# A change to a kernel

A Trainium2 kernel in Tile for eight cores. Each change is traced through the code before it is run; then its result is given, and at the end why.

## The inputs

From the reference program:

~~~python
kernel_name = 'mk_seq_postln_d1_jaxref_r4_942cfd'
~~~

The reference program's inputs, by name, type and shape, before any split over the cores:

~~~text
L0_attn_x: bfloat16 [4, 2048, 256]
L0_attn_sin: bfloat16 [1369, 16]
L0_attn_cos: bfloat16 [1369, 16]
L0_attn_w_qkv: bfloat16 [256, 768]
L0_attn_b_qkv: bfloat16 [768]
L0_attn_w_proj: bfloat16 [256, 256]
L0_attn_b_proj: bfloat16 [256]
L0_ffn_w_gate: bfloat16 [704, 256]
L0_ffn_w_up: bfloat16 [704, 256]
L0_ffn_w_down: bfloat16 [256, 704]
~~~

## The kernel

This version passes the check below.

~~~python
import concourse.bass as bass
import concourse.tile as tile
from concourse import mybir
from concourse.masks import make_identity
F32 = mybir.dt.float32
BF16 = mybir.dt.bfloat16
I32 = mybir.dt.int32
ALU = mybir.AluOpType
ACTF = mybir.ActivationFunctionType
AX = mybir.AxisListType
N_TOK, C, H, DH = 2048, 256, 16, 16
N_ROPE = 1369
PREFIX = N_TOK - N_ROPE
OWN = N_TOK // 2
INTER = 704
GROUP = [list(range(8))]
ALL = ("core_a", "core_b", "hbm")
def input_shard_spec():
    return {
        "L0_attn_x": (("core_a", "core_b"), None, None),
        "L0_ffn_w_gate": (ALL, None),
        "L0_ffn_w_up": (ALL, None),
        "L0_ffn_w_down": (ALL, None),
    }
def kernel(tc, ins, outs):
    nc = tc.nc
    x = ins["L0_attn_x"]
    cos, sin = ins["L0_attn_cos"], ins["L0_attn_sin"]
    w_qkv, b_qkv = ins["L0_attn_w_qkv"], ins["L0_attn_b_qkv"]
    w_proj, b_proj = ins["L0_attn_w_proj"], ins["L0_attn_b_proj"]
    w_gate, w_up, w_down = ins["L0_ffn_w_gate"], ins["L0_ffn_w_up"], ins["L0_ffn_w_down"]
    out = outs[0]
    V, S, G, T, SY = nc.vector, nc.scalar, nc.gpsimd, nc.tensor, nc.sync
    from contextlib import ExitStack
    with ExitStack() as es:
        pool = lambda **k: es.enter_context(tc.tile_pool(**k))
        cst = pool(name="cst", bufs=1)
        dram = pool(name="dram", bufs=1, space=bass.MemoryType.DRAM)
        wk = pool(name="wk", bufs=2)
        pP = pool(name="pP", bufs=14)
        psS = es.enter_context(tc.psum_pool(name="psS", bufs=3))
        psO = es.enter_context(tc.psum_pool(name="psO", bufs=1))
        psM = es.enter_context(tc.psum_pool(name="psM", bufs=1))
        pid = SY.partition_id()
        half = pid % 2
        vpid = V.partition_id()
        vhalf = vpid % 2
        csn = cst.tile([128, 2, 16, DH], BF16, name="csn")
        V.memset(csn[:, 0], 1.0)
        V.memset(csn[:, 1], 0.0)
        p0, j0 = PREFIX // 16, PREFIX % 16
        for i, src in ((0, cos), (1, sin)):
            S.dma_start(
                out=csn[p0 + 1 : 128, i],
                in_=src[16 - j0 : N_ROPE, :].rearrange("(p j) d -> p j d", j=16),
            )
            S.dma_start(out=csn[p0 : p0 + 1, i, j0:16, :], in_=src[0 : 16 - j0, :].unsqueeze(0))
        xn = cst.tile([128, 16, C], BF16, name="xn")
        xv = x[0, :, :].rearrange("(p j) c -> p j c", j=16)
        wqkv = cst.tile([128, 2, 3 * C], BF16, name="wqkv")
        wv_ = w_qkv[:, :].rearrange("(c p) n -> p c n", p=128)
        for q in range(4):
            hf = half if q < 2 else (1 - half)
            SY.dma_start(
                out=xn[:, q * 4 : q * 4 + 4, :],
                in_=xv[:, bass.ds(hf * 8 + (q % 2) * 4, 4), :],
            )
            if q == 0:
                S.dma_start(out=wqkv[:, :, 0 : 2 * C], in_=wv_[:, :, 0 : 2 * C])
        bqkv = cst.tile([1, 3 * C], BF16, name="bqkv")
        S.dma_start(out=bqkv[:], in_=b_qkv[:].unsqueeze(0))
        S.dma_start(out=wqkv[:, :, 2 * C : 3 * C], in_=wv_[:, :, 2 * C : 3 * C])
        bv_bc = cst.tile([128, C], BF16, name="bv_bc")
        SY.dma_start(out=bv_bc[:], in_=b_qkv[2 * C : 3 * C].partition_broadcast(128))
        bp_bc = cst.tile([128, C], BF16, name="bp_bc")
        SY.dma_start(out=bp_bc[:], in_=b_proj[:].partition_broadcast(128))
        wp = cst.tile([128, 2, C], BF16, name="wp")
        SY.dma_start(out=wp[:], in_=w_proj[:, :].rearrange("(c p) n -> p c n", p=128))
        wgu = cst.tile([88, 2, C], BF16, name="wgu")
        SY.dma_start(out=wgu[:, 0, :], in_=w_gate[:, :])
        SY.dma_start(out=wgu[:, 1, :], in_=w_up[:, :])
        wd = cst.tile([32, INTER], BF16, name="wd")
        SY.dma_start(out=wd[:], in_=w_down[:, :])
        es.enter_context(tc.manual_schedule(engines={
            mybir.EngineType.PE, mybir.EngineType.Activation, mybir.EngineType.DVE, mybir.EngineType.Pool}))
        ident = cst.tile([128, 128], BF16, name="ident")
        make_identity(nc, ident[:])
        identf = cst.tile([128, 128], F32, name="identf")
        one1 = cst.tile([1, 1], BF16, name="one1")
        G.memset(one1[:], 1.0)
        warm = cst.tile([1, 1], F32, name="warm")
        S.activation(warm[:], one1[:], ACTF.Exp)
        mhalf = cst.tile([128, 8], F32, name="mhalf")
        xT = [cst.tile([128, 2, 512], BF16, name=f"xT{i}") for i in range(4)]
        Tt = [cst.tile([128, 512], BF16, name=f"Tt{i}") for i in range(4)]
        KT = [[cst.tile([128, 512], BF16, name=f"KT{h}_{i}") for i in range(4)] for h in range(4)]
        QT = [[cst.tile([128, 512], BF16, name=f"QT{h}_{i}") for i in range(2)] for h in range(4)]
        vA = [cst.tile([128, 4, H, 32], BF16, name=f"vA{i}") for i in range(4)]
        tn = [cst.tile([128, 4, 4, 2, DH], BF16, name=f"tn{i}") for i in range(4)]
        bx = cst.tile([128, 8, C], F32, name="bx")
        bias_row = cst.tile([1, 2, H, 32], BF16, name="bias_row")
        wQK = [cst.tile([128, 2, H, 32], BF16, name=f"wqk{i}") for i in range(2)]
        bqk = cst.tile([128, 8], F32, name="bqk")
        def spread(eng, dst, src):
            eng.tensor_copy(dst[..., 0:16], src)
            eng.tensor_scalar(out=dst[..., 16:24], in0=src[..., 8:16], scalar1=-1.0, scalar2=0.0, op0=ALU.mult, op1=ALU.add)
            eng.tensor_copy(dst[..., 24:32], src[..., 0:8])
        for i in range(2):
            b_ = bqkv[:, i * C : (i + 1) * C].rearrange("p (h d) -> p h d", d=DH)
            d_ = bias_row[:, i]
            G.tensor_copy(d_[:, :, 0:16], b_)
            G.tensor_scalar(out=d_[:, :, 16:24], in0=b_[:, :, 8:16], scalar1=-1.0, scalar2=0.0, op0=ALU.mult, op1=ALU.add)
            G.tensor_copy(d_[:, :, 24:32], b_[:, :, 0:8])
        G.tensor_copy(identf[:], ident[:])
        G.memset(mhalf[:], -0.5)
        for k in range(4):
            G.memset(vA[k][:, :, :, 16:32], 0.0)
            G.memset(vA[k][:, :, :, 16:17], 1.0)
        def w_prep(i):
            for c in range(2):
                src = wqkv[:, c, i * C : (i + 1) * C].rearrange("p (h d) -> p h d", d=DH)
                d_ = wQK[i][:, c]
                V.tensor_copy(d_[:, :, 0:16], src)
                V.tensor_scalar(out=d_[:, :, 16:24], in0=src[:, :, 8:16], scalar1=-1.0, scalar2=None, op0=ALU.mult)
                V.tensor_copy(d_[:, :, 24:32], src[:, :, 0:8])
        dup = cst.tile([128, 4, 2, DH], BF16, name="dup")
        idv = ident[:].rearrange("p (g e d) -> p g e d", g=4, e=2)
        for e in range(2):
            V.tensor_tensor(out=dup[:, :, e, :], in0=idv[:, :, 0, :], in1=idv[:, :, 1, :], op=ALU.add)
        def psum(slot, shape, dt, name):
            if slot == "S":
                return psS.tile(shape, dt, name=name, tag="S")
            return psM.tile(shape, dt, name=name, tag="M")
        def tn_build(pc):
            hf = vhalf if pc < 2 else (1 - vhalf)
            for i in range(2):
                V.tensor_copy(
                    tn[pc][:, :, :, i, :],
                    csn[:, i, bass.ds(hf * 8 + (pc % 2) * 4, 4), :].unsqueeze(2).to_broadcast([128, 4, 4, DH]),
                )
        def do_T(pc, eng, slot="S"):
            ps = psum(slot, [128, 4, 128], BF16, "tps")
            for j in range(4):
                T.transpose(ps[:, j, :], tn[pc][:, j].rearrange("p g i d -> p (g i d)"), ident[:])
            f = S.copy if eng == "S" else V.tensor_copy
            f(Tt[pc][:], ps[:].rearrange("p j t -> p (j t)"))
        def do_xT(pc, eng, slot="S"):
            ps = psum(slot, [128, 2, 4, 128], BF16, "xps")
            for j in range(4):
                for c in range(2):
                    T.transpose(ps[:, c, j, :], xn[:, pc * 4 + j, c * 128 : c * 128 + 128], ident[:])
            f = S.copy if eng == "S" else V.tensor_copy
            f(xT[pc][:], ps[:].rearrange("p c j t -> p c (j t)"))
        def qk_mm(i, hg, pc, slot):
            ps = psum(slot, [128, 512], F32, "qkps")
            for c in range(2):
                T.matmul(
                    ps[:], lhsT=wQK[i][:, c, hg * 4 : hg * 4 + 4, :].rearrange("p h e -> p (h e)"),
                    rhs=xT[pc][:, c, :], start=(c == 0), stop=(c == 1),
                )
            return ps
        def do_K(hg, pc, slot="M"):
            ps = qk_mm(1, hg, pc, slot)
            V.scalar_tensor_tensor(
                out=KT[hg][pc][:], in0=ps[:], scalar=bqk[:, 4 + hg : 5 + hg], in1=Tt[pc][:], op0=ALU.add, op1=ALU.mult
            )
        def gen_Q(hg, pc, slot="M", eng="V"):
            yield ("M", 0.6)
            ps = qk_mm(0, hg, pc, slot)
            qq = wk.tile([128, 512], BF16, name="qq", tag="qq")
            V.scalar_tensor_tensor(
                out=qq[:], in0=ps[:], scalar=bqk[:, hg : hg + 1], in1=Tt[pc][:], op0=ALU.add, op1=ALU.mult
            )
            yield ("M", 0.6)
            ps2 = psum(slot, [128, 512], F32, "qdps")
            T.matmul(ps2[:], lhsT=dup[:].rearrange("p g e d -> p (g e d)"), rhs=qq[:], start=True, stop=True)
            (S.copy if eng == "S" else V.tensor_copy)(QT[hg][pc][:], ps2[:])
        def do_TX(pc):
            ps = psS.tile([128, 2, 1024], BF16, name="txps", tag="S")
            for j in range(4):
                T.transpose(ps[:, 0, j * 128 : j * 128 + 128], tn[pc][:, j].rearrange("p g i d -> p (g i d)"), ident[:])
            for j in range(4):
                for c in range(2):
                    o = (c * 4 + j) * 128
                    T.transpose(ps[:, 1, o : o + 128], xn[:, pc * 4 + j, c * 128 : c * 128 + 128], ident[:])
            V.tensor_copy(Tt[pc][:], ps[:, 0, 0:512])
            V.tensor_copy(xT[pc][:], ps[:, 1].rearrange("p (c t) -> p c t", c=2))
        def do_V4(pc):
            ps = psS.tile([128, 4, C], F32, name="vps", tag="S")
            for j in range(4):
                for c in range(2):
                    T.matmul(
                        ps[:, j], lhsT=xT[pc][:, c, j * 128 : j * 128 + 128],
                        rhs=wqkv[:, c, 2 * C : 3 * C], start=(c == 0), stop=(c == 1),
                    )
            V.tensor_tensor(
                out=vA[pc][:, :, :, 0:16], in0=ps[:].rearrange("p j (h d) -> p j h d", d=DH),
                in1=bv_bc[:].rearrange("p (h d) -> p h d", d=DH).unsqueeze(1).to_broadcast([128, 4, H, DH]), op=ALU.add,
            )
        us = lambda n: (70 + n) / 960.0 + 0.13
        def gen_quant(src, dst, P, nb, tg, half_scale=False):
            n = nb * 16
            yield ("D", us(n) + 0.4)
            am = wk.tile([P, nb], F32, name="am" + tg, tag="am" + tg)
            sc = wk.tile([P, nb], F32, name="sc" + tg, tag="sc" + tg)
            rc = wk.tile([P, nb], F32, name="rc" + tg, tag="rc" + tg)
            v = wk.tile([P, nb, 16], F32, name="v" + tg, tag="v" + tg)
            m = wk.tile([P, nb, 16], F32, name="m" + tg, tag="m" + tg)
            bc = lambda t: t[:].unsqueeze(2).to_broadcast([P, nb, 16])
            V.tensor_reduce(out=am[:], in_=src, axis=AX.X, op=ALU.max, apply_absolute_value=True)
            V.tensor_scalar(out=sc[:], in0=am[:], scalar1=(1.0 / 6.0) * (1 + 4e-7), scalar2=1e-12, op0=ALU.mult, op1=ALU.max)
            V.reciprocal(rc[:], sc[:])
            yield ("D", us(n))
            V.tensor_tensor(out=v[:], in0=src, in1=bc(rc), op=ALU.mult)
            yield ("D", us(n / 2))
            V.tensor_scalar(out=m[:].bitcast(I32), in0=v[:].bitcast(I32), scalar1=0x7F800000, scalar2=None, op0=ALU.bitwise_and)
            yield ("D", us(n / 2))
            V.tensor_scalar(out=m[:], in0=m[:], scalar1=1.0, scalar2=1.5 * 2.0**22, op0=ALU.max, op1=ALU.mult)
            yield ("D", us(n))
            V.tensor_tensor(out=v[:], in0=v[:], in1=m[:], op=ALU.add)
            yield ("D", us(n))
            V.tensor_tensor(out=v[:], in0=v[:], in1=m[:], op=ALU.subtract)
            if half_scale:
                V.tensor_scalar(out=sc[:], in0=sc[:], scalar1=0.5, scalar2=None, op0=ALU.mult)
            yield ("D", us(n))
            V.tensor_tensor(out=dst, in0=v[:], in1=bc(sc), op=ALU.mult)
        blk = lambda ap: ap.rearrange("p (b e) -> p b e", e=16)
        mine = cst.tile([128, 544], BF16, name="mine")
        every = cst.tile([128, 8, 544], BF16, name="every")
        DB = [(0, 128), (128, 256), (256, 352), (352, 480), (480, 608), (608, 704)]
        def gen_weights():
            gq = cst.tile([88, 2, C], BF16, name="gq")
            dq = cst.tile([32, INTER], BF16, name="dq")
            for i in range(2):
                yield from gen_quant(blk(wgu[:, i, :]), blk(gq[:, i, :]), 88, 16, "x", half_scale=(i == 1))
            yield from gen_quant(blk(wd[:]), blk(dq[:]), 32, 44, "h")
            yield ("M", 0.7)
            ps = psM.tile([128, 544], BF16, name="wps", tag="M")
            for i in range(2):
                for c in range(2):
                    T.transpose(ps[:, (i * 2 + c) * 88 : (i * 2 + c + 1) * 88], gq[:, i, c * 128 : c * 128 + 128], ident[0:88, 0:88])
            for c, (a, b) in enumerate(DB):
                T.transpose(ps[0 : b - a, 352 + c * 32 : 384 + c * 32], dq[:, a:b], ident[0:32, 0:32])
            V.memset(mine[96:128, :], 0.0)
            V.tensor_copy(mine[:, 0:352], ps[:, 0:352])
            for c, (a, b) in enumerate(DB):
                V.tensor_copy(mine[0 : b - a, 352 + c * 32 : 384 + c * 32], ps[0 : b - a, 352 + c * 32 : 384 + c * 32])
            with tc.collective(replica_groups=GROUP, shared_outs=[every[:]], sems=1) as cc:
                (recv,) = cc.sems
                cc.remote_dma_broadcast_einops(every[:], mine[:], remote_sem=recv, repeat="R p f -> S p R f")
                cc.wait_inc(recv, 16, acquire=[every[:]])
        CH = [(0, 256), (256, 256), (512, 256), (768, 128), (896, 128)]
        order = [(ci, hg) for hg in range(4) for ci in (0, 1)] + [(ci, hg) for ci in (2, 3, 4) for hg in range(4)]
        steps = []
        for n, (ci, hg) in enumerate(order):
            q0, Q = CH[ci]
            KS = 512 // Q
            for ktg in range(16 // KS):
                for pr in range(2):
                    steps.append((ci, q0, Q, hg, ktg * KS, KS, pr))
        NP = len(steps) // 2
        oT = psO.tile([128, 2, 256], F32, name="oT", tag="O")
        sts, Ps, ops, onat = {}, {}, {}, {}
        def emit_S(i):
            if i >= len(steps):
                return
            ci, q0, Q, hg, kt0, KS, pr = steps[i]
            for b in act + list(bg):
                if isinstance(b, Bg) and b.key in ((hg, "K"), (hg, "Q", q0 // 512)):
                    b.run()
            s = psS.tile([128, 2, 512], F32, name="sT", tag="S")
            qc = q0 % 512
            for k in range(KS):
                for gi in range(2):
                    r = 32 * (2 * pr + gi)
                    kt = kt0 + k
                    T.matmul(
                        s[:, gi, k * Q : (k + 1) * Q],
                        lhsT=KT[hg][kt // 4][r : r + 32, (kt % 4) * 128 : (kt % 4) * 128 + 128],
                        rhs=QT[hg][q0 // 512][r : r + 32, qc : qc + Q], start=True, stop=True,
                    )
            sts[i] = s
        def emit_E(i):
            p = pP.tile([128, 2, 512], BF16, name="pT", tag="P")
            S.activation(p[:], sts.pop(i)[:], ACTF.Exp, scale=0.25)
            Ps[i] = p
        def emit_PV(g):
            ci, q0, Q, hg, kt0, KS, _ = steps[2 * g]
            if kt0 == 0:
                ops[ci, hg] = oT[:, order.index((ci, hg)) % 2]
            o = ops[ci, hg]
            for k in range(KS):
                for pr in range(2):
                    p = Ps[2 * g + pr]
                    for gi in range(2):
                        h4 = 2 * pr + gi
                        kt = kt0 + k
                        T.matmul(
                            o[32 * h4 : 32 * h4 + 32, 0:Q], lhsT=vA[kt // 4][:, kt % 4, hg * 4 + h4, :],
                            rhs=p[:, gi, k * Q : (k + 1) * Q], start=(kt == 0), stop=(kt == 15),
                        )
            del Ps[2 * g], Ps[2 * g + 1]
            return kt0 + KS == 16
        def gen_finish_hg(ci, hg):
            q0, Q = CH[ci]
            nt = Q // 128
            o = ops.pop((ci, hg))
            if hg == 0:
                onat[ci] = wk.tile([128, nt, C], BF16, name="onat", tag="onat", bufs=4)
            yield ("D", us(Q))
            osb = wk.tile([128, Q], F32, name="osb", tag="osb")
            V.tensor_copy(osb[:], o[:, 0:Q])
            yield ("M", 0.5)
            ps = psM.tile([128, nt, 4, 32], F32, name="onps", tag="M")
            for t in range(nt):
                T.transpose(ps[:, t].rearrange("p g e -> p (g e)"), osb[:, t * 128 : t * 128 + 128], identf[:])
            rc = wk.tile([128, nt, 4], F32, name="rcl", tag="rcl")
            V.reciprocal(rc[:], ps[:, :, :, 16])
            V.tensor_tensor(
                out=onat[ci][:, :, hg * 64 : hg * 64 + 64].rearrange("p t (g d) -> p t g d", d=DH),
                in0=ps[:, :, :, 0:16], in1=rc[:].unsqueeze(3).to_broadcast([128, nt, 4, DH]), op=ALU.mult,
            )
        obs, left = {}, {}
        def gen_ln(src, dst, tg):
            yield ("D", us(256) + 0.3)
            st6 = wk.tile([128, 6], F32, name="st6" + tg, tag="st6" + tg)
            mv = wk.tile([128, 2], F32, name="mv" + tg, tag="mv" + tg)
            rs = wk.tile([128, 1], F32, name="rs" + tg, tag="rs" + tg)
            V.bn_stats(st6[:], src)
            V.bn_aggr(mv[:], st6[:])
            V.tensor_scalar(out=rs[:], in0=mv[:, 1:2], scalar1=1e-5, scalar2=None, op0=ALU.add)
            G.tensor_tensor(out=rs[:], in0=rs[:], in1=mhalf[:, 0:1], op=ALU.pow)
            yield ("L", 0.9)
            yield ("D", us(256))
            V.tensor_scalar(out=dst, in0=src, scalar1=mv[:, 0:1], scalar2=rs[:], op0=ALU.subtract, op1=ALU.mult)
        def send_out(ci):
            q0, Q = CH[ci]
            nt, j = Q // 128, q0 // 128
            every_o = wk.tile([128, 8, nt, C], BF16, name="every_o", tag="every_o")
            with tc.collective(replica_groups=GROUP, shared_outs=[every_o[:]], sems=1) as cc:
                (recv,) = cc.sems
                cc.remote_dma_broadcast_einops(
                    every_o[:].rearrange("p r t c -> p r (t c)"), obs[ci][:].rearrange("p t c -> p (t c)"),
                    remote_sem=recv, repeat="R p f -> S p R f",
                )
                cc.wait_inc(recv, 16, acquire=[every_o[:]])
            dst = out[:, :, :].rearrange("b (p h j) c -> p b h j c", h=2, p=128)
            last = ci == len(CH) - 1
            for r in range(8):
                e = S if last and r % 2 else SY
                e.dma_start(out=dst[:, r // 2, r % 2, j : j + nt, :], in_=every_o[:, r])
        def gen_ffn(ci, t, later):
            q0, Q = CH[ci]
            nt, j = Q // 128, q0 // 128 + t
            if t == 0:
                obs[ci] = wk.tile([128, nt, C], BF16, name="ob", tag="ob", bufs=3)
                left[ci] = nt
            yield ("M", us(256))
            on = onat[ci]
            ps = psM.tile([128, 2, 128], BF16, name="otps", tag="M")
            for c in range(2):
                T.transpose(ps[:, c, :], on[:, t, c * 128 : c * 128 + 128], ident[:])
            oTb = wk.tile([128, 2, 128], BF16, name="oTb", tag="oTb")
            V.tensor_copy(oTb[:], ps[:])
            yield ("M", us(256))
            yp = psM.tile([128, C], F32, name="yp", tag="M")
            for c in range(2):
                T.matmul(yp[:], lhsT=oTb[:, c, :], rhs=wp[:, c, :], start=(c == 0), stop=(c == 1))
            y = wk.tile([128, C], F32, name="y", tag="y")
            V.tensor_tensor(out=y[:], in0=yp[:], in1=bx[:, j, :], op=ALU.add)
            x1 = wk.tile([128, C], F32, name="x1", tag="x1")
            yield from gen_ln(y[:], x1[:], "a")
            xq = wk.tile([128, C], BF16, name="xq", tag="xq")
            yield from gen_quant(blk(x1[:]), blk(xq[:]), 128, 16, "x")
            yield ("M", us(256))
            ps = psM.tile([128, 2, 128], BF16, name="xqps", tag="M")
            for c in range(2):
                T.transpose(ps[:, c, :], xq[:, c * 128 : c * 128 + 128], ident[:])
            xqT = wk.tile([128, 2, 128], BF16, name="xqT", tag="xqT")
            V.tensor_copy(xqT[:], ps[:])
            h = wk.tile([128, INTER], F32, name="h", tag="h")
            for s in range(2):
                yield ("G", 2 * us(352))
                gu = psS.tile([128, 2, 512], F32, name="gu", tag="S")
                for i in range(2):
                    for c in range(2):
                        o = (i * 2 + c) * 88
                        T.matmul(
                            gu[:, i, 0:352], lhsT=xqT[:, c, :], rhs=every[:, 4 * s : 4 * s + 4, o : o + 88],
                            start=(c == 0), stop=(c == 1),
                        )
                def fin(gu=gu, s=s):
                    th = wk.tile([128, 352], F32, name="th", tag="th")
                    S.activation(th[:], gu[:, 0, 0:352], ACTF.Tanh, scale=0.5)
                    def rest():
                        V.scalar_tensor_tensor(
                            out=th[:], in0=th[:], scalar=1.0, in1=gu[:, 0, 0:352], op0=ALU.add, op1=ALU.mult
                        )
                        V.tensor_tensor(out=h[:, s * 352 : s * 352 + 352], in0=th[:], in1=gu[:, 1, 0:352], op=ALU.mult)
                    return rest
                later(fin)
            yield ("W", 0)
            hq = wk.tile([128, INTER], BF16, name="hq", tag="hq")
            yield from gen_quant(blk(h[:]), blk(hq[:]), 128, 44, "h")
            yield ("M", us(704))
            ps = psM.tile([128, 6, 128], BF16, name="hqps", tag="M")
            for c, (a, b) in enumerate(DB):
                T.transpose(ps[0 : b - a, c, :], hq[:, a:b], ident[:])
            hqT = wk.tile([128, 6, 128], BF16, name="hqT", tag="hqT")
            for c in (0, 3):
                V.tensor_copy(hqT[:, c : c + 2, :], ps[:, c : c + 2, :])
                V.tensor_copy(hqT[0:96, c + 2, :], ps[0:96, c + 2, :])
            yield ("M", us(256))
            y2 = psM.tile([128, C], F32, name="y2", tag="M")
            for c, (a, b) in enumerate(DB):
                T.matmul(
                    y2[:].rearrange("p (r n) -> p r n", r=8), lhsT=hqT[0 : b - a, c, :],
                    rhs=every[0 : b - a, :, 352 + c * 32 : 384 + c * 32], start=(c == 0), stop=(c == 5),
                )
            z = wk.tile([128, C], F32, name="z", tag="z")
            V.tensor_tensor(out=z[:], in0=y2[:], in1=x1[:], op=ALU.add)
            yield from gen_ln(z[:], obs[ci][:, t], "b")
            left[ci] -= 1
            if left[ci] == 0:
                send_out(ci)
        from collections import deque
        bg = deque()
        pri, act = [], []
        class Bg:
            def __init__(self, make, key=None):
                self.key = key
                self.wait = 0
                self.ready = 0.0
                self.gen = make(self)
                self.step()
            def step(self):
                self.next = next(self.gen, None)
            def run(self):
                while self.next:
                    self.step()
        tn_build(0)
        w_prep(1)
        w_prep(0)
        do_T(0, "S")
        do_xT(0, "V")
        bps = psM.tile([128, 8], F32, name="bps", tag="M")
        for i in range(2):
            for hg in range(4):
                T.matmul(
                    bps[:, i * 4 + hg : i * 4 + hg + 1],
                    lhsT=bias_row[:, i, hg * 4 : hg * 4 + 4, :].rearrange("p h e -> p (h e)"),
                    rhs=one1[:], start=True, stop=True,
                )
        V.tensor_copy(bqk[:], bps[:])
        gq0 = Bg(lambda b: gen_Q(0, 0, "S", "S"))
        gq0.step()
        do_K(0, 0, "S")
        gq0.run()
        emit_S(0)
        tn_build(1)
        do_TX(1)
        emit_S(1)
        emit_S(2)
        do_K(0, 1, "M")
        early = {
            0: [(1.8, lambda: (tn_build(2), do_TX(2)))], 1: [(0.75, lambda: do_K(0, 2))],
            2: [(1.8, lambda: (tn_build(3), do_TX(3)))], 3: [(0.75, lambda: do_K(0, 3)), (1.2, lambda: do_V4(0))],
            5: [(1.2, lambda: do_V4(1))], 7: [(1.2, lambda: do_V4(2))], 9: [(1.2, lambda: do_V4(3))],
        }
        def gen_K(hg):
            for pc in range(4):
                yield ("M", us(512))
                do_K(hg, pc)
        def gen_misc():
            yield ("D", 0)
            for j in range(8):
                G.tensor_tensor(out=bx[:, j, :], in0=xn[:, j, :], in1=bp_bc[:], op=ALU.add)
        gperiod = 0
        todo_T = deque()
        def later_for(b):
            def later(fn):
                b.wait += 1
                def f():
                    rest = fn()
                    def r():
                        rest()
                        b.ready = clk["dve"] + 0.15
                        b.wait -= 1
                    return r
                todo_T.append((gperiod + 2, f))
            return later
        for hg in range(1, 4):
            bg.append(Bg(lambda b, hg=hg: gen_Q(hg, 0), (hg, "Q", 0)))
            bg.append(Bg(lambda b, hg=hg: gen_K(hg), (hg, "K")))
        bg.append(lambda b: gen_misc())
        bg.append(lambda b: gen_weights())
        for hg in range(4):
            bg.append(Bg(lambda b, hg=hg: gen_Q(hg, 1), (hg, "Q", 1)))
        def on_pv(g):
            ci, q0, Q, hg, _, _, _ = steps[2 * g]
            pri.append(Bg(lambda b: gen_finish_hg(ci, hg)))
            if hg == 3:
                for t in range(Q // 128):
                    bg.append((lambda b, t=t: gen_ffn(ci, t, later_for(b)), pri[-1]))
        LAG = 4
        pv_next = 0
        clk = {"act": 0.0, "dve": 0.0, "m": 0.0}
        def spend(b, cost, at):
            clk["dve"] = max(clk["dve"], at) + cost
            b.ready = clk["dve"]
        def background(g, mmax, now, end, lim):
            while len(act) < 2 and bg:
                e = bg[0]
                if isinstance(e, tuple):
                    if e[1].next:
                        break
                    e = e[0]
                bg.popleft()
                act.append(e if isinstance(e, Bg) else Bg(e))
            for b in pri + act:
                while b.next and b.next[0] in "DLW":
                    kind, cost = b.next
                    if kind == "W":
                        if b.wait:
                            break
                    elif kind == "L":
                        b.ready += cost
                    else:
                        at = max(clk["dve"], now)
                        if b.ready > at + 0.3 or at > lim:
                            break
                        spend(b, cost, max(at, b.ready))
                    b.step()
            m_used = g_used = 0
            for b in pri + act:
                while b.next and b.next[0] in "MG" and b.ready + 0.15 <= end:
                    kind, cost = b.next
                    if kind == "M":
                        if m_used >= mmax or clk["m"] > end or clk["dve"] > end + 0.7:
                            break
                        m_used += 1
                        spend(b, cost, end + 0.4)
                        clk["m"] = b.ready
                    else:
                        if g_used or g + 2 >= NP:
                            break
                        g_used += 1
                    b.step()
            pri[:] = [b for b in pri if b.next]
            act[:] = [b for b in act if b.next]
        for g in range(NP):
            gperiod = g
            now = clk["act"]
            emit_E(2 * g)
            fins = []
            while todo_T and todo_T[0][0] <= g:
                fins.append(todo_T.popleft()[1]())
                clk["act"] += 0.344
            emit_E(2 * g + 1)
            end = clk["act"] = clk["act"] + 1.81
            emit_S(2 * g + 3)
            emit_S(2 * g + 4)
            lag = LAG if g < NP - 12 else max(1, LAG - (g - (NP - 12)) // 3)
            while pv_next <= g - lag:
                if emit_PV(pv_next):
                    on_pv(pv_next)
                pv_next += 1
            for cost, fn in early.pop(g, []):
                fn()
                clk["dve"] = max(clk["dve"], end) + cost
            background(g, 2 if g < 8 else 1, now, end, now + 0.9 if fins else end - 0.2)
            for fn in fins:
                clk["dve"] = max(clk["dve"], now + 1.5) + 2 * us(352)
                fn()
        while pv_next < NP:
            if emit_PV(pv_next):
                on_pv(pv_next)
            pv_next += 1
        while todo_T:
            todo_T.popleft()[1]()()
        while pri or act or bg:
            gperiod = 0
            for b in pri + act:
                b.ready = 0
            clk = {"act": 0.0, "dve": 0.0, "m": 0.0}
            background(-10, 3, 1e6, 1e6, 1e9)
            fins = []
            while todo_T:
                fins.append(todo_T.popleft()[1]())
            for fn in fins:
                fn()
~~~

## The check

Each version is built for the chip and then run in the instruction-level simulator with its race detector on. The run must end, and the outputs must be finite and agree with the reference within bounds. A version can fail by a data race, a semaphore race, a deadlock, NaN or inf, wrong values, a read of memory that it has not written, or a refusal by the build. The simulator fills memory that was never written with NaN and refuses most reads of bytes that still belong to an earlier tile. Tile gives a tile its slot at its first write; tiles of one tag take their slots in the order in which the code first writes them, while other ready work may be reordered; a deadlock over slots is found when the kernel is built. The race detector takes semaphore waits and drains, with what follows from them, as order. Queue order serves between TensorE's matmuls and transposes, except in the row-tile case below; on another engine it does not order a compute instruction's write after an earlier compute instruction's read, whatever the distance. It also counts as data races, when nothing orders them, two engines on one PSUM bank and 32-partition quadrant, reads included; two matmuls from different row tiles of one tiling mode into one bank and quadrant; and two Pool instructions in which different Q7 cores both read or both write the same 16 partitions, the cores being counted from each operand's start partition. A wait on an engine's compute instruction covers its earlier compute instructions. Most reads of SBUF or PSUM bytes last written under another tensor's name are refused, padding included.

## Change 1, to the kernel above

~~~diff
--- before.py
+++ after.py
@@ -36,7 +36,7 @@
         pool = lambda **k: es.enter_context(tc.tile_pool(**k))
         cst = pool(name="cst", bufs=1)
         dram = pool(name="dram", bufs=1, space=bass.MemoryType.DRAM)
-        wk = pool(name="wk", bufs=2)
+        wk = pool(name="wk", bufs=3)
         pP = pool(name="pP", bufs=14)
         psS = es.enter_context(tc.psum_pool(name="psS", bufs=3))
         psO = es.enter_context(tc.psum_pool(name="psO", bufs=1))
@@ -160,20 +160,23 @@
                 )
             return ps
         def do_K(hg, pc, slot="M"):
-            ps = qk_mm(1, hg, pc, slot)
+            k_evac(hg, pc, qk_mm(1, hg, pc, slot))
+        def k_evac(hg, pc, ps):
             V.scalar_tensor_tensor(
                 out=KT[hg][pc][:], in0=ps[:], scalar=bqk[:, 4 + hg : 5 + hg], in1=Tt[pc][:], op0=ALU.add, op1=ALU.mult
             )
         def gen_Q(hg, pc, slot="M", eng="V"):
-            yield ("M", 0.6)
+            yield ("M", 0)
             ps = qk_mm(0, hg, pc, slot)
+            yield ("E", us(512))
             qq = wk.tile([128, 512], BF16, name="qq", tag="qq")
             V.scalar_tensor_tensor(
                 out=qq[:], in0=ps[:], scalar=bqk[:, hg : hg + 1], in1=Tt[pc][:], op0=ALU.add, op1=ALU.mult
             )
-            yield ("M", 0.6)
+            yield ("M", 0)
             ps2 = psum(slot, [128, 512], F32, "qdps")
             T.matmul(ps2[:], lhsT=dup[:].rearrange("p g e d -> p (g e d)"), rhs=qq[:], start=True, stop=True)
+            yield ("E", us(512))
             (S.copy if eng == "S" else V.tensor_copy)(QT[hg][pc][:], ps2[:])
         def do_TX(pc):
             ps = psS.tile([128, 2, 1024], BF16, name="txps", tag="S")
@@ -198,32 +201,32 @@
                 in1=bv_bc[:].rearrange("p (h d) -> p h d", d=DH).unsqueeze(1).to_broadcast([128, 4, H, DH]), op=ALU.add,
             )
         us = lambda n: (70 + n) / 960.0 + 0.13
-        def gen_quant(src, dst, P, nb, tg, half_scale=False):
+        def gen_quant(src, dst, P, nb, tg, half_scale=False, over=False):
             n = nb * 16
             yield ("D", us(n) + 0.4)
             am = wk.tile([P, nb], F32, name="am" + tg, tag="am" + tg)
             sc = wk.tile([P, nb], F32, name="sc" + tg, tag="sc" + tg)
             rc = wk.tile([P, nb], F32, name="rc" + tg, tag="rc" + tg)
-            v = wk.tile([P, nb, 16], F32, name="v" + tg, tag="v" + tg)
+            v = src if over else wk.tile([P, nb, 16], F32, name="v" + tg, tag="v" + tg)[:]
             m = wk.tile([P, nb, 16], F32, name="m" + tg, tag="m" + tg)
             bc = lambda t: t[:].unsqueeze(2).to_broadcast([P, nb, 16])
             V.tensor_reduce(out=am[:], in_=src, axis=AX.X, op=ALU.max, apply_absolute_value=True)
             V.tensor_scalar(out=sc[:], in0=am[:], scalar1=(1.0 / 6.0) * (1 + 4e-7), scalar2=1e-12, op0=ALU.mult, op1=ALU.max)
             V.reciprocal(rc[:], sc[:])
             yield ("D", us(n))
-            V.tensor_tensor(out=v[:], in0=src, in1=bc(rc), op=ALU.mult)
+            V.tensor_tensor(out=v, in0=src, in1=bc(rc), op=ALU.mult)
             yield ("D", us(n / 2))
-            V.tensor_scalar(out=m[:].bitcast(I32), in0=v[:].bitcast(I32), scalar1=0x7F800000, scalar2=None, op0=ALU.bitwise_and)
+            V.tensor_scalar(out=m[:].bitcast(I32), in0=v.bitcast(I32), scalar1=0x7F800000, scalar2=None, op0=ALU.bitwise_and)
             yield ("D", us(n / 2))
             V.tensor_scalar(out=m[:], in0=m[:], scalar1=1.0, scalar2=1.5 * 2.0**22, op0=ALU.max, op1=ALU.mult)
             yield ("D", us(n))
-            V.tensor_tensor(out=v[:], in0=v[:], in1=m[:], op=ALU.add)
+            V.tensor_tensor(out=v, in0=v, in1=m[:], op=ALU.add)
             yield ("D", us(n))
-            V.tensor_tensor(out=v[:], in0=v[:], in1=m[:], op=ALU.subtract)
+            V.tensor_tensor(out=v, in0=v, in1=m[:], op=ALU.subtract)
             if half_scale:
                 V.tensor_scalar(out=sc[:], in0=sc[:], scalar1=0.5, scalar2=None, op0=ALU.mult)
             yield ("D", us(n))
-            V.tensor_tensor(out=dst, in0=v[:], in1=bc(sc), op=ALU.mult)
+            V.tensor_tensor(out=dst, in0=v, in1=bc(sc), op=ALU.mult)
         blk = lambda ap: ap.rearrange("p (b e) -> p b e", e=16)
         mine = cst.tile([128, 544], BF16, name="mine")
         every = cst.tile([128, 8, 544], BF16, name="every")
@@ -233,14 +236,17 @@
             dq = cst.tile([32, INTER], BF16, name="dq")
             for i in range(2):
                 yield from gen_quant(blk(wgu[:, i, :]), blk(gq[:, i, :]), 88, 16, "x", half_scale=(i == 1))
-            yield from gen_quant(blk(wd[:]), blk(dq[:]), 32, 44, "h")
-            yield ("M", 0.7)
+            wdf = wk.tile([32, INTER], F32, name="h", tag="h")
+            G.tensor_copy(wdf[:], wd[:])
+            yield from gen_quant(blk(wdf[:]), blk(dq[:]), 32, 44, "h", over=True)
+            yield ("M", 0)
             ps = psM.tile([128, 544], BF16, name="wps", tag="M")
             for i in range(2):
                 for c in range(2):
                     T.transpose(ps[:, (i * 2 + c) * 88 : (i * 2 + c + 1) * 88], gq[:, i, c * 128 : c * 128 + 128], ident[0:88, 0:88])
             for c, (a, b) in enumerate(DB):
                 T.transpose(ps[0 : b - a, 352 + c * 32 : 384 + c * 32], dq[:, a:b], ident[0:32, 0:32])
+            yield ("E", 1.2)
             V.memset(mine[96:128, :], 0.0)
             V.tensor_copy(mine[:, 0:352], ps[:, 0:352])
             for c, (a, b) in enumerate(DB):
@@ -266,7 +272,8 @@
                 return
             ci, q0, Q, hg, kt0, KS, pr = steps[i]
             for b in act + list(bg):
-                if isinstance(b, Bg) and b.key in ((hg, "K"), (hg, "Q", q0 // 512)):
+                if isinstance(b, Bg) and b.next and b.key in ((hg, "K"), (hg, "Q", q0 // 512)):
+                    flush_m()
                     b.run()
             s = psS.tile([128, 2, 512], F32, name="sT", tag="S")
             qc = q0 % 512
@@ -310,10 +317,11 @@
             yield ("D", us(Q))
             osb = wk.tile([128, Q], F32, name="osb", tag="osb")
             V.tensor_copy(osb[:], o[:, 0:Q])
-            yield ("M", 0.5)
+            yield ("M", 0)
             ps = psM.tile([128, nt, 4, 32], F32, name="onps", tag="M")
             for t in range(nt):
                 T.transpose(ps[:, t].rearrange("p g e -> p (g e)"), osb[:, t * 128 : t * 128 + 128], identf[:])
+            yield ("E", 0.5)
             rc = wk.tile([128, nt, 4], F32, name="rcl", tag="rcl")
             V.reciprocal(rc[:], ps[:, :, :, 16])
             V.tensor_tensor(
@@ -336,7 +344,7 @@
         def send_out(ci):
             q0, Q = CH[ci]
             nt, j = Q // 128, q0 // 128
-            every_o = wk.tile([128, 8, nt, C], BF16, name="every_o", tag="every_o")
+            every_o = wk.tile([128, 8, nt, C], BF16, name="every_o", tag="every_o", bufs=2)
             with tc.collective(replica_groups=GROUP, shared_outs=[every_o[:]], sems=1) as cc:
                 (recv,) = cc.sems
                 cc.remote_dma_broadcast_einops(
@@ -355,27 +363,30 @@
             if t == 0:
                 obs[ci] = wk.tile([128, nt, C], BF16, name="ob", tag="ob", bufs=3)
                 left[ci] = nt
-            yield ("M", us(256))
+            yield ("M", 0)
             on = onat[ci]
             ps = psM.tile([128, 2, 128], BF16, name="otps", tag="M")
             for c in range(2):
                 T.transpose(ps[:, c, :], on[:, t, c * 128 : c * 128 + 128], ident[:])
+            yield ("E", us(128))
             oTb = wk.tile([128, 2, 128], BF16, name="oTb", tag="oTb")
             V.tensor_copy(oTb[:], ps[:])
-            yield ("M", us(256))
+            yield ("M", 0)
             yp = psM.tile([128, C], F32, name="yp", tag="M")
             for c in range(2):
                 T.matmul(yp[:], lhsT=oTb[:, c, :], rhs=wp[:, c, :], start=(c == 0), stop=(c == 1))
+            yield ("E", us(256))
             y = wk.tile([128, C], F32, name="y", tag="y")
             V.tensor_tensor(out=y[:], in0=yp[:], in1=bx[:, j, :], op=ALU.add)
             x1 = wk.tile([128, C], F32, name="x1", tag="x1")
             yield from gen_ln(y[:], x1[:], "a")
             xq = wk.tile([128, C], BF16, name="xq", tag="xq")
             yield from gen_quant(blk(x1[:]), blk(xq[:]), 128, 16, "x")
-            yield ("M", us(256))
+            yield ("M", 0)
             ps = psM.tile([128, 2, 128], BF16, name="xqps", tag="M")
             for c in range(2):
                 T.transpose(ps[:, c, :], xq[:, c * 128 : c * 128 + 128], ident[:])
+            yield ("E", us(128))
             xqT = wk.tile([128, 2, 128], BF16, name="xqT", tag="xqT")
             V.tensor_copy(xqT[:], ps[:])
             h = wk.tile([128, INTER], F32, name="h", tag="h")
@@ -401,29 +412,32 @@
                 later(fin)
             yield ("W", 0)
             hq = wk.tile([128, INTER], BF16, name="hq", tag="hq")
-            yield from gen_quant(blk(h[:]), blk(hq[:]), 128, 44, "h")
-            yield ("M", us(704))
+            yield from gen_quant(blk(h[:]), blk(hq[:]), 128, 44, "h", over=True)
+            yield ("M", 0)
             ps = psM.tile([128, 6, 128], BF16, name="hqps", tag="M")
             for c, (a, b) in enumerate(DB):
                 T.transpose(ps[0 : b - a, c, :], hq[:, a:b], ident[:])
+            yield ("E", us(384))
             hqT = wk.tile([128, 6, 128], BF16, name="hqT", tag="hqT")
             for c in (0, 3):
                 V.tensor_copy(hqT[:, c : c + 2, :], ps[:, c : c + 2, :])
                 V.tensor_copy(hqT[0:96, c + 2, :], ps[0:96, c + 2, :])
-            yield ("M", us(256))
+            yield ("M", 0)
             y2 = psM.tile([128, C], F32, name="y2", tag="M")
             for c, (a, b) in enumerate(DB):
                 T.matmul(
                     y2[:].rearrange("p (r n) -> p r n", r=8), lhsT=hqT[0 : b - a, c, :],
                     rhs=every[0 : b - a, :, 352 + c * 32 : 384 + c * 32], start=(c == 0), stop=(c == 5),
                 )
-            z = wk.tile([128, C], F32, name="z", tag="z")
+            yield ("E", us(256))
+            z = wk.tile([128, C], F32, name="z", tag="y")
             V.tensor_tensor(out=z[:], in0=y2[:], in1=x1[:], op=ALU.add)
             yield from gen_ln(z[:], obs[ci][:, t], "b")
             left[ci] -= 1
             if left[ci] == 0:
                 send_out(ci)
         from collections import deque
+        clk = {"act": 0.0, "dve": 0.0, "m": 0.0}
         bg = deque()
         pri, act = [], []
         class Bg:
@@ -438,6 +452,11 @@
             def run(self):
                 while self.next:
                     self.step()
+        def flush_m():
+            for b in pri + act:
+                if b.next and b.next[0] == "E":
+                    b.step()
+            clk["m"] = 0.0
         tn_build(0)
         w_prep(1)
         w_prep(0)
@@ -454,6 +473,7 @@
         V.tensor_copy(bqk[:], bps[:])
         gq0 = Bg(lambda b: gen_Q(0, 0, "S", "S"))
         gq0.step()
+        gq0.step()
         do_K(0, 0, "S")
         gq0.run()
         emit_S(0)
@@ -469,8 +489,10 @@
         }
         def gen_K(hg):
             for pc in range(4):
-                yield ("M", us(512))
-                do_K(hg, pc)
+                yield ("M", 0)
+                ps = qk_mm(1, hg, pc, "M")
+                yield ("E", us(512))
+                k_evac(hg, pc, ps)
         def gen_misc():
             yield ("D", 0)
             for j in range(8):
@@ -504,12 +526,11 @@
                     bg.append((lambda b, t=t: gen_ffn(ci, t, later_for(b)), pri[-1]))
         LAG = 4
         pv_next = 0
-        clk = {"act": 0.0, "dve": 0.0, "m": 0.0}
         def spend(b, cost, at):
             clk["dve"] = max(clk["dve"], at) + cost
             b.ready = clk["dve"]
-        def background(g, mmax, now, end, lim):
-            while len(act) < 2 and bg:
+        def background(g, now, end, lim):
+            while len(act) < 3 and bg:
                 e = bg[0]
                 if isinstance(e, tuple):
                     if e[1].next:
@@ -518,7 +539,7 @@
                 bg.popleft()
                 act.append(e if isinstance(e, Bg) else Bg(e))
             for b in pri + act:
-                while b.next and b.next[0] in "DLW":
+                while b.next and b.next[0] in "DELW":
                     kind, cost = b.next
                     if kind == "W":
                         if b.wait:
@@ -527,20 +548,21 @@
                         b.ready += cost
                     else:
                         at = max(clk["dve"], now)
-                        if b.ready > at + 0.3 or at > lim:
+                        if b.ready > at + 0.2 or at > lim:
                             break
                         spend(b, cost, max(at, b.ready))
+                        if kind == "E":
+                            clk["m"] = b.ready
                     b.step()
-            m_used = g_used = 0
+            g_used = 0
             for b in pri + act:
                 while b.next and b.next[0] in "MG" and b.ready + 0.15 <= end:
                     kind, cost = b.next
                     if kind == "M":
-                        if m_used >= mmax or clk["m"] > end or clk["dve"] > end + 0.7:
+                        if clk["m"] > end:
                             break
-                        m_used += 1
-                        spend(b, cost, end + 0.4)
-                        clk["m"] = b.ready
+                        b.ready = end + 0.4
+                        clk["m"] = 1e9
                     else:
                         if g_used or g + 2 >= NP:
                             break
@@ -566,9 +588,10 @@
                     on_pv(pv_next)
                 pv_next += 1
             for cost, fn in early.pop(g, []):
+                flush_m()
                 fn()
                 clk["dve"] = max(clk["dve"], end) + cost
-            background(g, 2 if g < 8 else 1, now, end, now + 0.9 if fins else end - 0.2)
+            background(g, now, end, now + 0.9 if fins else end - 0.2)
             for fn in fins:
                 clk["dve"] = max(clk["dve"], now + 1.5) + 2 * us(352)
                 fn()
@@ -581,9 +604,10 @@
         while pri or act or bg:
             gperiod = 0
             for b in pri + act:
-                b.ready = 0
-            clk = {"act": 0.0, "dve": 0.0, "m": 0.0}
-            background(-10, 3, 1e6, 1e6, 1e9)
+                b.ready = 0.0
+            clk["dve"] = 0.0
+            clk["m"] = 0.0 if clk["m"] < 1e8 else clk["m"]
+            background(-10, 1e6, 1e6, 1e9)
             fins = []
             while todo_T:
                 fins.append(todo_T.popleft()[1]())
~~~

### Trace

1. Hunks in order.
- `wk` goes to `bufs=3`: every untagged-count SBUF tag gains a slot.
- `do_K` is split into matmul and `k_evac`; `gen_Q` gets `"E"` yields between PSUM write and PSUM read (tags M/S, `qq`).
- `gen_quant` gains `over`, which makes `v` the source itself; tag `vh` disappears.
- `gen_weights` adds `wdf` (tag `h`, Pool copy) and an `"E"`.
- `emit_S` calls `flush_m()` and tests `b.next`.
- `gen_finish_hg` and `gen_ffn` get `"E"`; `z` takes tag `y`; `every_o` is pinned to `bufs=2`.
- `clk` moves up; `flush_m` is new; `gq0.step()` is doubled; `gen_K` is split.
- `background` loses `mmax`, allows three in `act`, handles `"E"`, and uses `clk["m"] = 1e9` as a lock. The tail keeps that lock.

2. Does SBUF still hold it? Bytes per partition, tiny tiles counted as 32.
- `cst`: csn 1024, xn 8192, wqkv 3072, bqkv 1536, bv/bp 1024, wp 1024, wgu 1024, wd 1408, ident+identf 768, three tiny 96, xT 8192, Tt 4096, KT 16384, QT 8192, vA 16384, tn 4096, bx 8192, bias_row 2048, wQK 4096, bqk 32, dup 256, mine 1088, every 8704, gq 1024, dq 1408. Sum 103360.
- `pP`: 14 x 2048 = 28672.
- `wk` at three: qq 1024, x-quant 2240, h-quant 576+2816, osb 1024, rcl 32, ln 192, oTb 512, y 1024, x1 1024, xq 512, xqT 512, h 2816, th 1408, hq 1408, hqT 1536 = 18656; times 3 = 55968.
- Fixed counts: onat 4096, every_o 16384, ob 3072 = 23552.

The total is 211552. The Trainium skill's SBUF page gives about 208 KiB (212992) after the descriptor scratch. It fits with about 1,200 bytes left. Keeping `z` or `vh` separate would not have fitted.

3. `psM` has one slot. Can a second M tile be written in program order before the first is read? M branch: `if clk["m"] > end: break`, then `clk["m"] = 1e9` and `b.step()`. The generator now stands at `"E"`, so its inner loop ends, and every other generator meets 1e9 > end. The lock is dropped at `clk["m"] = b.ready` just before the evacuating `b.step()`, or in `flush_m`, which steps whichever generator stands at `"E"`. Every `("M", 0)` in the printed generators is followed by an `("E", ...)`, so no lock is left without a holder.

4. M users outside `background`: `bps` and `do_K(0, 1, "M")` come before any background work. Early `do_K` calls follow `flush_m()`. In `emit_S`, `flush_m()` precedes `b.run()`, which runs M, E, M, E in sequence, each tile read before the next is written. If `b` itself stood at `"E"`, the flush evacuates it and `run` carries on. Resetting `clk["m"]` to 0.0 is then truthful.

5. `gq0`, by hand: the constructor stops at the first M; the first `step` does `qk_mm` and stops at E; the second writes `qq` and stops at M; `do_K(0,0,"S")` uses another S slot; `run` does `qdps` and the ScalarE copy into `QT[0][0]` before `emit_S(0)`. The doubled step matches the extra yield.

6. Tail. Round with M: `b.ready = 1e6+0.4`, lock 1e9, kept by `if clk["m"] < 1e8 else clk["m"]`. Next round: ready 0.0, at 1e6 <= 1e9, E runs, `clk["m"]` is just above 1e6, so M waits one round; then it is reset to 0.0. Each round advances something, so the loop ends. `clk` is now one dictionary, defined before `flush_m` can use it.

7. Could a delayed E make a cycle between PE and DVE? The evacuation sits on DVE after the PE matmul in program order. That matmul needs only the M slot, released by an earlier DVE read, and operands written earlier. Nothing placed between M and E on PE needs this evacuation. No back edge appears.

8. `gu` in psS: one G per period, read out by `rest` two periods later. With `act` at 3, two can be live when `emit_S` allocates; a third is written after that period's PV and just before the first one's `rest`. A single generator's two G yields already give consecutive periods, and the third S slot still cycles through `emit_E`. `act` at 3 does not raise this, since `g_used` still limits it.

9. `oT` halves alternate, so `osb` must be copied before the PV two heads later; the tightest case is four groups per head (ci 3 and 4). `pri` is served first, a new `Bg` has ready 0.0, and the gate is `at > lim`. After fins, dve is about now+2.64, which is at most 0.85 into the next period, below 0.9 or 1.6. A longer chain blocks one period, after which `max(dve, now+1.5)` brings it back. The copy comes within about two periods, and four or more are available.

10. An E of the third `act` entry may be held back while older entries fill DVE. An h quantization costs about 6 µs, roughly four periods, so two of them hold it about eight; then both need M and stop. A waiting finish holds `osb`: four live copies would need about twelve periods, and there are three slots. Other `wk` tags: a generator holds at most one live tile of each, and at most three run. `y` dies at the end of `gen_ln`, before its own `z`, so tag `y` also stays at three.

11. `onat` (4) and `ob` (3). `onat[4]` is first written near period 119; the readers of `onat[0]` start near 60 and take two M turns. `ob` spans at most ci 2, 3 and 4 at once. Both close.

12. `every` and `bx` before use: weights stand ahead of all ffn entries, and K/Q for head 3 are forced by about period 46. Weights cost about 14 µs of DVE, so they end near 60. The first ffn starts near 60 and reaches G only after two M/E pairs, a layer norm and a quantization, about ten periods on.

13. `over=True`: `am` is reduced from `src` before the first overwrite; later operations are elementwise over the same address pattern, and `h` has no reader afterwards. `bitcast(I32)` acts on an fp32 pattern for both `wdf` and `h`, equal in element size. `wdf` is written whole, 32 x 704, by Pool from SBUF, which is legal, before the reduce. Rounding values are unchanged.

14. Weighing: no fault was followed to an end. The riskiest new access is the M tile read at a later E, closed by `clk["m"] = 1e9` together with `flush_m()`; after it comes the margin of about 1,200 bytes. The forecast is a pass.

Verdict before the run: it passes the check (chance of passing: 82 in 100).

### Result

The version passed the check.

## Why change 1 passed

A near version deadlocked:

~~~text
concourse.bass_interp.DeadlockException: Deadlock detected!
Tile qkps_362 (needed by I-363, InstMatmult from kernel.py::157) is waiting for a slot of tag 'M' of pool 'psM' (bufs=1); all of that tag's slots are held by qkps_345.
If the tiles on a line above must be live at the same time, raise bufs= for their tag or give some of them another tag.
Core 0, ins I-364, InstMatmult from kernel.py::157 deadlocked waiting for instruction I-363, InstMatmult from kernel.py::157 to start in instruction I-364
Core 0, ins I-365, InstTensorScalarPtr from kernel.py::165 deadlocked waiting for instruction I-364, InstMatmult from kernel.py::157 to complete in instruction I-365
[cut]
~~~

From that version to this one:

~~~diff
--- before.py
+++ after.py
@@ -273,5 +273,6 @@
             ci, q0, Q, hg, kt0, KS, pr = steps[i]
             for b in act + list(bg):
-                if isinstance(b, Bg) and b.key in ((hg, "K"), (hg, "Q", q0 // 512)):
+                if isinstance(b, Bg) and b.next and b.key in ((hg, "K"), (hg, "Q", q0 // 512)):
+                    flush_m()
                     b.run()
             s = psS.tile([128, 2, 512], F32, name="sT", tag="S")
@@ -437,4 +438,5 @@
                 send_out(ci)
         from collections import deque
+        clk = {"act": 0.0, "dve": 0.0, "m": 0.0}
         bg = deque()
         pri, act = [], []
@@ -451,4 +453,9 @@
                 while self.next:
                     self.step()
+        def flush_m():
+            for b in pri + act:
+                if b.next and b.next[0] == "E":
+                    b.step()
+            clk["m"] = 0.0
         tn_build(0)
         w_prep(1)
@@ -520,5 +527,4 @@
         LAG = 4
         pv_next = 0
-        clk = {"act": 0.0, "dve": 0.0, "m": 0.0}
         def spend(b, cost, at):
             clk["dve"] = max(clk["dve"], at) + cost
@@ -583,4 +589,5 @@
                 pv_next += 1
             for cost, fn in early.pop(g, []):
+                flush_m()
                 fn()
                 clk["dve"] = max(clk["dve"], end) + cost
@@ -598,6 +605,7 @@
             gperiod = 0
             for b in pri + act:
-                b.ready = 0
-            clk = {"act": 0.0, "dve": 0.0, "m": 0.0}
+                b.ready = 0.0
+            clk["dve"] = 0.0
+            clk["m"] = 0.0 if clk["m"] < 1e8 else clk["m"]
             background(-10, 1e6, 1e6, 1e9)
             fins = []
~~~

`psM` has one slot, and this change puts an `("E", ...)` yield between the matmul that fills an M tile and the VectorE read that frees it. Any M tile first written in that gap waits for an evacuation placed later in program order. Inside `background`, `clk["m"] = 1e9` keeps other generators out. Code outside it ignores that lock.

The near version has the split but no `flush_m`. Its message says `qkps_362` waits for tag `'M'`, held by `qkps_345`. I-363 and I-364 come from the `qk_mm` matmul and I-365 is the K evacuation; the message does not name the caller. Likely it is the early `do_K(0, 2)`: in period 0 `background` steps `gen_Q(1, 0)` to its E, and period 1 runs its early entry before `background`. The next M matmul then waits for a slot whose release stands behind it, and Tile reports the cycle.

Here `flush_m()` before `fn()` steps the generator standing at `"E"`, so the slot's reader is issued first. The same call guards `b.run()` in `emit_S`; a failure by that path is not run. The one-slot rule comes from the code, and the message confirms it.

On a chip. No chip run of this version is shown, and a pass in the simulator leaves that open.

The trace in hindsight. The forecast was right. Steps 3 and 4 decided it: the lock inside `background`, and `flush_m()` at the two users outside it.

Step 9 is false in "four or more are available". `NP` is 128 and `lag` shrinks over the last 12 periods. PV 115 and 116 both fall in period 119, and PV 119 and 120 in 122. Head 0 of the last chunk therefore has three `background` calls (119, 120, 121) before its `oT` half is reused. The "about two periods" that step estimated still fits.

Step 12 undercounts in "two M/E pairs": `gen_ffn` passes three before its first G, for `otps`, `yp` and `xqps`, which only adds room before `every` is read.

Step 2's 211552 bytes recount correctly. Steps 9, 10 and 12 rest partly on modelled times; the pass settles those doubts for this schedule only, along with the space margin.

To carry over. When a change separates the write of a single-slot PSUM tile from the read that frees it, list every place that can write another tile of that tag in between, including direct calls outside the scheduler that holds the lock. Check that each one issues the pending read first.
